# A change to a kernel

A Trainium2 kernel in Tile for eight cores. Each change is traced through the code before it is run; then its result is given, and at the end why.

## The inputs

From the reference program:

~~~python
kernel_name = 'mk_adaln_d1_jaxref_r8_846b46'
_drawn_inputs = setup_float32
def setup_float32(seed: int=0):
    np.random.seed(seed)
    _w = jnp.asarray
    def _L0_attn_setup():
        import jax, jax.numpy as jnp
        import numpy as np
        N_FILTERS = 128
        N_HEADS = 16
        key = jax.random.key(0)
        k1, k2, k3 = jax.random.split(key, 3)
        x = jax.random.normal(k1, (8, 128, N_FILTERS), dtype=jnp.float32)
        w_qkv = jax.random.normal(k2, (N_FILTERS, N_FILTERS * 3), dtype=jnp.float32) * (0.02 / N_FILTERS) ** 0.5
        w_out = jax.random.normal(k3, (N_FILTERS, N_FILTERS), dtype=jnp.float32) * (0.02 / N_FILTERS) ** 0.5
        return {'x': x, 'w_qkv': w_qkv, 'w_out': w_out}
    _L0_attn_in = _L0_attn_setup()
    def _L0_ffn_setup():
        import jax, jax.numpy as jnp
        import numpy as np
        TOP_K = 2
        EPS = 1e-20
        def _moe(x, w_router, w_gate, w_up, w_down):
            B, S, D = x.shape
            E = w_router.shape[1]
            xf = x.reshape(-1, D)
            T = xf.shape[0]
            scores = jax.nn.softmax(xf @ w_router, axis=-1)
            topk_w, topk_idx = jax.lax.top_k(scores, TOP_K)
            topk_w = topk_w / (jnp.sum(topk_w, axis=-1, keepdims=True) + EPS)
            comb = jnp.zeros((T, E), dtype=xf.dtype).at[jnp.arange(T)[:, None], topk_idx].set(topk_w)
            g = jnp.einsum('td,edh->eth', xf, w_gate)
            u = jnp.einsum('td,edh->eth', xf, w_up)
            h = jax.nn.silu(g) * u
            out_e = jnp.einsum('eth,ehd->etd', h, w_down)
            y = jnp.einsum('etd,te->td', out_e, comb)
            return y.reshape(B, S, D)
        key = jax.random.key(0)
        ks = jax.random.split(key, 5)
        B, S, D, E, H = (2, 256, 128, 8, 176)
        sd = 1.0 / np.sqrt(D)
        sh = 1.0 / np.sqrt(H)
        return {'x': jax.random.normal(ks[0], (B, S, D), dtype=jnp.float32), 'w_router': jax.random.normal(ks[1], (D, E), dtype=jnp.float32) * sd, 'w_gate': jax.random.normal(ks[2], (E, D, H), dtype=jnp.float32) * sd, 'w_up': jax.random.normal(ks[3], (E, D, H), dtype=jnp.float32) * sd, 'w_down': jax.random.normal(ks[4], (E, H, D), dtype=jnp.float32) * sh}
    _L0_ffn_in = _L0_ffn_setup()
    _L0_c = _w((lambda *s: np.random.randn(*s).astype(np.float32) * 0.05)(8, 128))
    _L0_wmod = _w((lambda *s: np.random.randn(*s).astype(np.float32) * 0.05)(128, 6 * 128) * 128 ** (-0.5))
    _d = {'L0_attn_x': _L0_attn_in['x'], 'L0_attn_w_qkv': _L0_attn_in['w_qkv'], 'L0_attn_w_out': _L0_attn_in['w_out'], 'L0_ffn_w_router': _L0_ffn_in['w_router'], 'L0_ffn_w_gate': _L0_ffn_in['w_gate'], 'L0_ffn_w_up': _L0_ffn_in['w_up'], 'L0_ffn_w_down': _L0_ffn_in['w_down'], 'L0_c': _L0_c, 'L0_wmod': _L0_wmod}
    _x0 = _d['L0_attn_x']
    _d['L0_attn_x'] = jax.random.normal(jax.random.fold_in(jax.random.key(0), 1), (8, 512, 128), dtype=_x0.dtype)
    del _x0
    return _d
def setup_float32(seed=0):
    import zlib
    import numpy as np
    out = dict(_drawn_inputs(seed))
    spreads = {}
    factors = {'L0_attn_w_qkv': 22.25, 'L0_attn_w_out': 22.821}
    for name, (base, spread) in spreads.items():
        noise = np.random.default_rng([zlib.crc32(name.encode()), seed]).standard_normal(out[name].shape)
        drawn = base * np.exp(spread * noise) if base else spread * noise
        out[name] = jnp.asarray(drawn.astype(out[name].dtype))
    for name, factor in factors.items():
        out[name] = (out[name] * factor).astype(out[name].dtype)
    return out
def setup_inputs():
    return {k: jnp.asarray(v).astype(jnp.bfloat16) for k, v in setup_float32(0).items()}
~~~

## The kernel

This version passes the check below.

~~~python
from contextlib import ExitStack
import concourse.bass as bass
from concourse import mybir
F32 = mybir.dt.float32
BF16 = mybir.dt.bfloat16
ACT = mybir.ActivationFunctionType
OP = mybir.AluOpType
PSUM = bass.MemoryType.PSUM
N = 512
D = 128
H = 16
E = 8
HID = 176
NJ = E * HID // 128
EPS = 1e-5
SCALE = 128.0 ** -0.5
def input_shard_spec():
    mesh = ("core_a", "core_b", "hbm")
    return {"L0_attn_x": (mesh, None, None), "L0_c": (mesh, None)}
def pieces():
    out = []
    for j in range(NJ):
        lo, hi = j * 128, (j + 1) * 128
        for e in range(lo // HID, (hi - 1) // HID + 1):
            a, b = max(lo, e * HID), min(hi, (e + 1) * HID)
            out.append((j, e, a - lo, b - lo, a - e * HID, b - e * HID))
    return out
def kernel(tc, ins, outs):
    nc = tc.nc
    x_d, c_d = ins["L0_attn_x"], ins["L0_c"]
    out = outs[0]
    with ExitStack() as st:
        cp = st.enter_context(tc.tile_pool(name="const", bufs=1))
        wk = st.enter_context(tc.tile_pool(name="work", bufs=2))
        pp = st.enter_context(tc.tile_pool(name="probs", bufs=3))
        ps_s = st.enter_context(tc.tile_pool(name="ps_s", bufs=2, space=PSUM))
        ps_av = st.enter_context(tc.tile_pool(name="ps_av", bufs=1, space=PSUM))
        ps_m = st.enter_context(tc.tile_pool(name="ps_m", bufs=3, space=PSUM))
        xs = cp.tile([128, 4, D], BF16, name="xs")
        nc.sync.dma_start(out=xs[:], in_=x_d[0].rearrange("(j p) d -> p j d", p=128))
        cT = cp.tile([128, 1], BF16, name="cT")
        nc.scalar.dma_start(out=cT[:], in_=c_d[:, :].rearrange("o k -> k o"))
        wmod = cp.tile([128, 6 * D], BF16, name="wmod")
        nc.scalar.dma_start(out=wmod[:], in_=ins["L0_wmod"][:, :])
        wqkv = cp.tile([128, 3 * D], BF16, name="wqkv")
        nc.sync.dma_start(out=wqkv[:], in_=ins["L0_attn_w_qkv"][:, :])
        wo = cp.tile([128, D], BF16, name="wo")
        nc.sync.dma_start(out=wo[:], in_=ins["L0_attn_w_out"][:, :])
        wr = cp.tile([128, E], BF16, name="wr")
        nc.sync.dma_start(out=wr[:], in_=ins["L0_ffn_w_router"][:, :])
        wg = cp.tile([128, E, HID], BF16, name="wg")
        nc.sync.dma_start(out=wg[:], in_=ins["L0_ffn_w_gate"].rearrange("e d h -> d e h"))
        wu = cp.tile([128, E, HID], BF16, name="wu")
        nc.sync.dma_start(out=wu[:], in_=ins["L0_ffn_w_up"].rearrange("e d h -> d e h"))
        wd = cp.tile([128, NJ, D], BF16, name="wd")
        nc.sync.dma_start(
            out=wd[:],
            in_=ins["L0_ffn_w_down"].rearrange("e h d -> (e h) d").rearrange("(j p) d -> p j d", p=128),
        )
        ident = cp.tile([128, 128], BF16, name="ident")
        nc.gpsimd.memset(ident[:], 1.0)
        nc.gpsimd.affine_select(out=ident[:], in_=ident[:], pattern=[[-1, 128]], compare_op=OP.is_equal,
                                fill=0.0, base=0, channel_multiplier=1)
        mask = cp.tile([128, 8], F32, name="mask")
        nc.gpsimd.memset(mask[:], 1.0)
        nc.gpsimd.affine_select(out=mask[:], in_=mask[:], pattern=[[-8, 8]], compare_op=OP.is_ge,
                                fill=0.0, base=0, channel_multiplier=1)
        nc.gpsimd.affine_select(out=mask[:], in_=mask[:], pattern=[[8, 8]], compare_op=OP.is_ge,
                                fill=0.0, base=7, channel_multiplier=-1)
        ind = cp.tile([128, 8], F32, name="ind")
        nc.gpsimd.memset(ind[:], 1.0)
        nc.gpsimd.affine_select(out=ind[:], in_=ind[:], pattern=[[-1, 8]], compare_op=OP.is_equal,
                                fill=0.0, base=-64, channel_multiplier=1)
        nhalf = cp.tile([128, 4], F32, name="nhalf")
        nc.gpsimd.memset(nhalf[:], -0.5)
        epst = cp.tile([128, 1], F32, name="epst")
        nc.gpsimd.memset(epst[:], EPS)
        P = pieces()
        wuz = cp.tile([128, len(P), 128], BF16, name="wuz")
        nc.gpsimd.memset(wuz[:], 0.0)
        vt = cp.tile([128, 4, H, 9], BF16, name="vt")
        nc.gpsimd.memset(vt[:], 1.0)
        qT = cp.tile([128, 2, N], BF16, name="qT")
        nc.gpsimd.memset(qT[:], 0.0)
        kT = cp.tile([128, 2, N], BF16, name="kT")
        nc.gpsimd.memset(kT[:], 0.0)
        tc_ = cp.tile([128, 1], F32, name="tc_")
        nc.scalar.activation(out=tc_[:], in_=cT[:], func=ACT.Tanh, scale=0.5)
        ch = cp.tile([128, 1], F32, name="ch")
        nc.gpsimd.tensor_scalar(out=ch[:], in0=cT[:], scalar1=0.5, scalar2=None, op0=OP.mult)
        s1 = cp.tile([128, 128], BF16, name="s1")
        nc.scalar.activation(out=s1[:], in_=tc_[:].to_broadcast([128, 128]), func=ACT.Identity, scale=ch[:], bias=ch[:])
        pmod = ps_m.tile([128, 512], F32, tag="m", name="pmod")
        for j in range(6):
            nc.tensor.matmul(pmod[:, j:j + 1], lhsT=wmod[:, j * D:(j + 1) * D], rhs=s1[:, 0:1], start=True, stop=True)
        for i, j in enumerate((2, 5)):
            nc.tensor.matmul(pmod[:, 128 * (i + 1):128 * (i + 2)], lhsT=s1[:], rhs=wmod[:, j * D:(j + 1) * D],
                             start=True, stop=True)
        st1 = cp.tile([128, 4, 6], F32, name="st1")
        mv1 = cp.tile([128, 4, 2], F32, name="mv1")
        for t in range(4):
            nc.vector.bn_stats(out=st1[:, t, :], in_=xs[:, t, :])
        for t in range(4):
            nc.vector.bn_aggr(out=mv1[:, t, :], in_=st1[:, t, :])
        sd1 = cp.tile([128, 4], F32, name="sd1")
        nc.scalar.activation(out=sd1[:], in_=mv1[:, :, 1], func=ACT.Sqrt, bias=epst[:], scale=1.0)
        modT = cp.tile([128, 6], F32, name="modT")
        nc.vector.tensor_copy(out=modT[:], in_=pmod[:, 0:6])
        m1 = cp.tile([128, 6], F32, name="m1")
        nc.vector.tensor_scalar(out=m1[:], in0=modT[:], scalar1=1.0, scalar2=None, op0=OP.add)
        rs1 = cp.tile([128, 4], F32, name="rs1")
        nc.vector.reciprocal(out=rs1[:], in_=sd1[:])
        xn = cp.tile([128, 4, D], BF16, name="xn1")
        ptr = ps_m.tile([128, 512], BF16, tag="m", name="ptr")
        for t in range(4):
            nc.vector.tensor_scalar(out=xn[:, t, :], in0=xs[:, t, :], scalar1=mv1[:, t, 0:1], scalar2=rs1[:, t:t + 1],
                                    op0=OP.subtract, op1=OP.mult)
            nc.tensor.transpose(ptr[:, t * 128:(t + 1) * 128], xn[:, t, :], ident[:])
        hT = cp.tile([128, N], BF16, name="hT")
        nc.vector.tensor_scalar(out=hT[:, 0:256], in0=ptr[:, 0:256], scalar1=m1[:, 1:2], scalar2=modT[:, 0:1],
                                op0=OP.mult, op1=OP.add)
        nc.scalar.activation(out=hT[:, 256:512], in_=ptr[:, 256:512], func=ACT.Identity, scale=m1[:, 1:2],
                             bias=modT[:, 0:1])
        pq = ps_s.tile([128, 1024], F32, tag="s", name="pq")
        pk = ps_s.tile([128, 1024], F32, tag="s", name="pk")
        for hf in range(2):
            nc.tensor.matmul(pk[0:64, hf * 512:(hf + 1) * 512], lhsT=wqkv[:, D + hf * 64:D + (hf + 1) * 64], rhs=hT[:],
                             start=True, stop=True)
            nc.tensor.matmul(pq[0:64, hf * 512:(hf + 1) * 512], lhsT=wqkv[:, hf * 64:(hf + 1) * 64], rhs=hT[:],
                             start=True, stop=True)
        pv = ps_m.tile([128, 512], F32, tag="m", name="pv")
        for t in range(4):
            nc.tensor.matmul(pv[:, t * 128:(t + 1) * 128], lhsT=hT[:, t * 128:(t + 1) * 128], rhs=wqkv[:, 2 * D:3 * D],
                             start=True, stop=True)
        km = cp.tile([128, H, N], BF16, name="km")
        def mask_k(eng, h):
            eng.tensor_scalar(out=km[:, h, :], in0=kT[:, h // 8, :], scalar1=mask[:, h % 8:h % 8 + 1],
                              scalar2=ind[:, h % 8:h % 8 + 1], op0=OP.mult, op1=OP.add)
        nc.vector.tensor_copy(out=kT[0:64, 0, :], in_=pk[0:64, 0:512])
        nc.scalar.copy(out=qT[0:64, 0, :], in_=pq[0:64, 0:512])
        mask_k(nc.vector, 0)
        mask_k(nc.vector, 1)
        nc.scalar.copy(out=qT[0:64, 1, :], in_=pq[0:64, 512:1024])
        nc.vector.tensor_copy(out=kT[0:64, 1, :], in_=pk[0:64, 512:1024])
        mask_k(nc.vector, 2)
        mask_k(nc.gpsimd, 3)
        nc.vector.tensor_copy(out=vt[:, :, :, 0:8], in_=pv[:].rearrange("p (t h e) -> p t h e", t=4, h=H))
        for h in range(4, H):
            mask_k(nc.vector if h % 2 else nc.gpsimd, h)
        gab = cp.tile([128, 256], F32, name="gab")
        sgn = cp.tile([128, 256], F32, name="sgn")
        nc.vector.tensor_scalar(out=sgn[:], in0=pmod[:, 128:384], scalar1=0.0, scalar2=2.0, op0=OP.is_ge, op1=OP.mult)
        nc.vector.tensor_scalar(out=gab[:], in0=pmod[:, 128:384], scalar1=-1.0, scalar2=None, op0=OP.mult)
        nc.vector.scalar_tensor_tensor(out=gab[:], in0=gab[:], scalar=0.25, in1=pmod[:, 128:384], op0=OP.max, op1=OP.max)
        nc.vector.scalar_tensor_tensor(out=gab[:], in0=sgn[:], scalar=-1.0, in1=gab[:], op0=OP.add, op1=OP.mult)
        wog = cp.tile([128, D], BF16, name="wog")
        nc.gpsimd.tensor_tensor(out=wog[:], in0=wo[:], in1=gab[:, 0:128], op=OP.mult)
        for i, (j, e, a, b, ha, hb) in enumerate(P):
            nc.gpsimd.tensor_copy(out=wuz[:, i, a:b], in_=wu[:, e, ha:hb])
        gbh = cp.tile([128, 128], F32, name="gbh")
        nc.gpsimd.tensor_scalar(out=gbh[:], in0=gab[:, 128:256], scalar1=0.5, scalar2=None, op0=OP.mult)
        wdg = cp.tile([128, NJ, D], BF16, name="wdg")
        nc.gpsimd.tensor_tensor(out=wdg[:], in0=wd[:], in1=gbh[:].unsqueeze(1).to_broadcast([128, NJ, D]), op=OP.mult)
        wgf = wg[:].rearrange("p e h -> p (e h)")
        ysb = cp.tile([128, 4, D], BF16, name="ysb")
        C = 128
        HG = 2
        def attention(ci):
            q0 = ci * C
            av = ps_av.tile([128, H, 9], F32, tag="av", name="av")
            for g in range(H // HG):
                s = ps_s.tile([128, HG, 4, C], F32, tag="s", name="s")
                for i in range(HG):
                    h = g * HG + i
                    for kb in range(4):
                        nc.tensor.matmul(s[:, i, kb, :], lhsT=km[:, h, kb * 128:(kb + 1) * 128],
                                         rhs=qT[:, h // 8, q0:q0 + C], start=True, stop=True)
                p = pp.tile([128, HG, 4, C], BF16, tag="p", name="p")
                nc.scalar.activation(out=p[:], in_=s[:], func=ACT.Exp, scale=SCALE)
                for i in range(HG):
                    h = g * HG + i
                    for kb in range(4):
                        nc.tensor.matmul(av[:, h, :], lhsT=p[:, i, kb, :], rhs=vt[:, kb, h, :],
                                         start=(kb == 0), stop=(kb == 3))
            return av
        def project(ci, av):
            rl = wk.tile([128, H, 1], F32, tag="rl", name="rl")
            nc.vector.reciprocal(out=rl[:], in_=av[:, :, 8:9])
            o = wk.tile([128, H, 8], BF16, tag="o", name="o")
            nc.vector.tensor_tensor(out=o[:], in0=av[:, :, 0:8], in1=rl[:].to_broadcast([128, H, 8]), op=OP.mult)
            po = ps_m.tile([128, C], BF16, tag="m", name="po")
            nc.tensor.transpose(po[:], o[:].rearrange("p h e -> p (h e)"), ident[:])
            oT = wk.tile([128, C], BF16, tag="oT", name="oT")
            nc.vector.tensor_copy(out=oT[:], in_=po[:])
            pa = ps_m.tile([128, D], F32, tag="m", name="pa")
            nc.tensor.matmul(pa[:], lhsT=oT[:], rhs=wog[:], start=True, stop=True)
            x1 = wk.tile([128, D], F32, tag="x1", name="x1")
            nc.vector.tensor_tensor(out=x1[:], in0=pa[:], in1=xs[:, ci, :], op=OP.add)
            st_ = wk.tile([128, 6], F32, name="st2", tag="st2")
            mv = wk.tile([128, 2], F32, name="mv2", tag="mv2")
            nc.vector.bn_stats(out=st_[:], in_=x1[:])
            nc.vector.bn_aggr(out=mv[:], in_=st_[:])
            rs = wk.tile([128, 1], F32, name="rs2", tag="rs2")
            ve = wk.tile([128, 1], F32, name="ve2", tag="ve2")
            nc.vector.tensor_scalar(out=ve[:], in0=mv[:, 1:2], scalar1=EPS, scalar2=None, op0=OP.add)
            nc.gpsimd.tensor_tensor(out=rs[:], in0=ve[:], in1=nhalf[:, 0:1], op=OP.pow)
            xn2 = wk.tile([128, D], BF16, name="xn2", tag="xn2")
            nc.vector.tensor_scalar(out=xn2[:], in0=x1[:], scalar1=mv[:, 0:1], scalar2=rs[:], op0=OP.subtract, op1=OP.mult)
            pt = ps_m.tile([128, C], BF16, tag="m", name="pt")
            nc.tensor.transpose(pt[:], xn2[:], ident[:])
            h2 = wk.tile([128, C], BF16, tag="h2", name="h2")
            nc.vector.tensor_scalar(out=h2[:], in0=pt[:], scalar1=m1[:, 4:5], scalar2=modT[:, 3:4], op0=OP.mult, op1=OP.add)
            return x1, h2
        def moe(ci, x1, h2):
            pr = ps_m.tile([128, E], F32, tag="m", name="pr")
            nc.tensor.matmul(pr[:], lhsT=h2[:], rhs=wr[:], start=True, stop=True)
            top = wk.tile([128, 8], F32, tag="top", name="top")
            nc.vector.max(out=top[:], in_=pr[:])
            nm = wk.tile([128, 1], F32, tag="nm", name="nm")
            nc.vector.tensor_scalar(out=nm[:], in0=top[:, 0:1], scalar1=-1.0, scalar2=None, op0=OP.mult)
            ex = wk.tile([128, E], F32, tag="ex", name="ex")
            z = wk.tile([128, 1], F32, tag="z", name="z")
            nc.scalar.activation(out=ex[:], in_=pr[:], func=ACT.Exp, bias=nm[:], accum_out=z[:])
            es = wk.tile([128, E], F32, tag="es", name="es")
            s12 = wk.tile([128, 1], F32, tag="s12", name="s12")
            nc.vector.scalar_tensor_tensor(out=es[:], in0=pr[:], scalar=top[:, 1:2], in1=ex[:],
                                           op0=OP.is_ge, op1=OP.mult, accum_out=s12[:])
            sz = wk.tile([128, 1], F32, tag="sz", name="sz")
            nc.vector.scalar_tensor_tensor(out=sz[:], in0=z[:], scalar=1e-20, in1=s12[:], op0=OP.mult, op1=OP.add)
            nc.vector.reciprocal(out=sz[:], in_=sz[:])
            cb = wk.tile([128, E], BF16, tag="cb", name="cb")
            nc.vector.tensor_scalar(out=cb[:], in0=es[:], scalar1=sz[:], scalar2=None, op0=OP.mult)
            xe = wk.tile([128, E, C], BF16, tag="xe", name="xe")
            for e in range(0, E, 4):
                pb = ps_m.tile([128, 4, C], F32, tag="m", name="pb")
                for i in range(4):
                    nc.tensor.matmul(pb[:, i, :], lhsT=cb[:, e + i:e + i + 1].to_broadcast([128, 128]), rhs=ident[:],
                                     start=True, stop=True)
                nc.vector.tensor_tensor(out=xe[:, e:e + 4, :], in0=pb[:], in1=h2[:].unsqueeze(1).to_broadcast([128, 4, C]),
                                        op=OP.mult)
            hh = wk.tile([128, NJ, C], BF16, tag="hh", name="hh")
            JB = 2
            for j0 in range(0, NJ, JB):
                n = min(JB, NJ - j0)
                gu = ps_m.tile([128, 2, JB, C], F32, tag="m", name="gu")
                for i in range(n):
                    j = j0 + i
                    nc.tensor.matmul(gu[:, 0, i, :], lhsT=wgf[:, j * 128:(j + 1) * 128], rhs=h2[:], start=True, stop=True)
                    mine = [(i_, q[1]) for i_, q in enumerate(P) if q[0] == j]
                    for k, (i_, e) in enumerate(mine):
                        nc.tensor.matmul(gu[:, 1, i, :], lhsT=wuz[:, i_, :], rhs=xe[:, e, :], start=(k == 0),
                                         stop=(k == len(mine) - 1))
                tg = wk.tile([128, JB, C], BF16, tag="tg", name="tg", bufs=3)
                nc.scalar.activation(out=tg[:, 0:n], in_=gu[:, 0, 0:n], func=ACT.Tanh, scale=0.5)
                hg = wk.tile([128, JB, C], BF16, tag="hg", name="hg", bufs=3)
                nc.vector.scalar_tensor_tensor(out=hg[:, 0:n], in0=tg[:, 0:n], scalar=1.0, in1=gu[:, 0, 0:n],
                                               op0=OP.add, op1=OP.mult)
                nc.vector.tensor_tensor(out=hh[:, j0:j0 + n], in0=hg[:, 0:n], in1=gu[:, 1, 0:n], op=OP.mult)
            py = ps_m.tile([128, D], F32, tag="m", name="py")
            for j in range(NJ):
                nc.tensor.matmul(py[:], lhsT=hh[:, j, :], rhs=wdg[:, j, :], start=(j == 0), stop=(j == NJ - 1))
            nc.vector.tensor_tensor(out=ysb[:, ci, :], in0=py[:], in1=x1[:], op=OP.add)
        for ci in range(N // C):
            av = attention(ci)
            x1, h2 = project(ci, av)
            moe(ci, x1, h2)
        every = cp.tile([128, 8, 4 * D], BF16, name="every")
        with tc.collective(replica_groups=[list(range(8))], shared_outs=[every[:]], sems=1) as cc:
            (recv,) = cc.sems
            cc.remote_dma_broadcast_einops(every[:], ysb[:].rearrange("p j d -> p (j d)"), remote_sem=recv,
                                           repeat="R p f -> S p R f")
            cc.wait_inc(recv, 16, acquire=[every[:]])
        for r in range(8):
            eng = (nc.sync, nc.scalar)[r % 2]
            eng.dma_start(out=out[r].rearrange("(j p) d -> p j d", p=128),
                          in_=every[:, r, :].rearrange("p (j d) -> p j d", j=4))
~~~

## The check

Each version is built for the chip and then run in the instruction-level simulator with its race detector on. The run must end, and the outputs must be finite and agree with the reference within bounds. A version can fail by a data race, a semaphore race, a deadlock, NaN or inf, wrong values, a read of memory that it has not written, or a refusal by the build. The simulator fills memory that was never written with NaN and refuses most reads of bytes that still belong to an earlier tile. Tile gives a tile its slot at its first write; tiles of one tag take their slots in the order in which the code first writes them, while other ready work may be reordered; a deadlock over slots is found when the kernel is built.

## Change 1, to the kernel above

~~~diff
--- before.py
+++ after.py
@@ -37,7 +37,7 @@
         ps_av = st.enter_context(tc.tile_pool(name="ps_av", bufs=1, space=PSUM))
         ps_m = st.enter_context(tc.tile_pool(name="ps_m", bufs=3, space=PSUM))
         xs = cp.tile([128, 4, D], BF16, name="xs")
-        nc.sync.dma_start(out=xs[:], in_=x_d[0].rearrange("(j p) d -> p j d", p=128))
+        nc.sync.dma_start(out=xs[:], in_=x_d[0].rearrange("(p j) d -> p j d", p=128))
         cT = cp.tile([128, 1], BF16, name="cT")
         nc.scalar.dma_start(out=cT[:], in_=c_d[:, :].rearrange("o k -> k o"))
         wmod = cp.tile([128, 6 * D], BF16, name="wmod")
@@ -57,10 +57,16 @@
             out=wd[:],
             in_=ins["L0_ffn_w_down"].rearrange("e h d -> (e h) d").rearrange("(j p) d -> p j d", p=128),
         )
+        ET = mybir.EngineType
+        st.enter_context(tc.manual_schedule(engines={ET.PE, ET.Activation, ET.DVE, ET.Pool}))
+        junk = cp.tile([128, 512], BF16, name="junk")
+        nc.vector.memset(junk[:], 0.0)
         ident = cp.tile([128, 128], BF16, name="ident")
         nc.gpsimd.memset(ident[:], 1.0)
         nc.gpsimd.affine_select(out=ident[:], in_=ident[:], pattern=[[-1, 128]], compare_op=OP.is_equal,
                                 fill=0.0, base=0, channel_multiplier=1)
+        nhalf = cp.tile([128, 4], F32, name="nhalf")
+        nc.gpsimd.memset(nhalf[:], -0.5)
         mask = cp.tile([128, 8], F32, name="mask")
         nc.gpsimd.memset(mask[:], 1.0)
         nc.gpsimd.affine_select(out=mask[:], in_=mask[:], pattern=[[-8, 8]], compare_op=OP.is_ge,
@@ -71,127 +77,127 @@
         nc.gpsimd.memset(ind[:], 1.0)
         nc.gpsimd.affine_select(out=ind[:], in_=ind[:], pattern=[[-1, 8]], compare_op=OP.is_equal,
                                 fill=0.0, base=-64, channel_multiplier=1)
-        nhalf = cp.tile([128, 4], F32, name="nhalf")
-        nc.gpsimd.memset(nhalf[:], -0.5)
-        epst = cp.tile([128, 1], F32, name="epst")
-        nc.gpsimd.memset(epst[:], EPS)
         P = pieces()
+        qT = cp.tile([128, 2, N], BF16, name="qT")
+        nc.vector.memset(qT[64:128], 0.0)
+        kT = cp.tile([128, 2, N], BF16, name="kT")
+        nc.vector.memset(kT[64:128], 0.0)
         wuz = cp.tile([128, len(P), 128], BF16, name="wuz")
-        nc.gpsimd.memset(wuz[:], 0.0)
+        nc.vector.memset(wuz[:], 0.0)
         vt = cp.tile([128, 4, H, 9], BF16, name="vt")
-        nc.gpsimd.memset(vt[:], 1.0)
-        qT = cp.tile([128, 2, N], BF16, name="qT")
-        nc.gpsimd.memset(qT[:], 0.0)
-        kT = cp.tile([128, 2, N], BF16, name="kT")
-        nc.gpsimd.memset(kT[:], 0.0)
         tc_ = cp.tile([128, 1], F32, name="tc_")
         nc.scalar.activation(out=tc_[:], in_=cT[:], func=ACT.Tanh, scale=0.5)
         ch = cp.tile([128, 1], F32, name="ch")
         nc.gpsimd.tensor_scalar(out=ch[:], in0=cT[:], scalar1=0.5, scalar2=None, op0=OP.mult)
         s1 = cp.tile([128, 128], BF16, name="s1")
         nc.scalar.activation(out=s1[:], in_=tc_[:].to_broadcast([128, 128]), func=ACT.Identity, scale=ch[:], bias=ch[:])
+        warm = ps_s.tile([128, 512], F32, tag="s", name="warm")
+        for i in range(7):
+            nc.tensor.matmul(warm[:], lhsT=junk[:, 0:128], rhs=junk[:], start=True, stop=True)
         pmod = ps_m.tile([128, 512], F32, tag="m", name="pmod")
         for j in range(6):
             nc.tensor.matmul(pmod[:, j:j + 1], lhsT=wmod[:, j * D:(j + 1) * D], rhs=s1[:, 0:1], start=True, stop=True)
         for i, j in enumerate((2, 5)):
             nc.tensor.matmul(pmod[:, 128 * (i + 1):128 * (i + 2)], lhsT=s1[:], rhs=wmod[:, j * D:(j + 1) * D],
                              start=True, stop=True)
+        for i in range(3):
+            nc.tensor.matmul(warm[:], lhsT=junk[:, 0:128], rhs=junk[:], start=True, stop=True)
         st1 = cp.tile([128, 4, 6], F32, name="st1")
         mv1 = cp.tile([128, 4, 2], F32, name="mv1")
-        for t in range(4):
-            nc.vector.bn_stats(out=st1[:, t, :], in_=xs[:, t, :])
-        for t in range(4):
-            nc.vector.bn_aggr(out=mv1[:, t, :], in_=st1[:, t, :])
-        sd1 = cp.tile([128, 4], F32, name="sd1")
-        nc.scalar.activation(out=sd1[:], in_=mv1[:, :, 1], func=ACT.Sqrt, bias=epst[:], scale=1.0)
-        modT = cp.tile([128, 6], F32, name="modT")
-        nc.vector.tensor_copy(out=modT[:], in_=pmod[:, 0:6])
-        m1 = cp.tile([128, 6], F32, name="m1")
-        nc.vector.tensor_scalar(out=m1[:], in0=modT[:], scalar1=1.0, scalar2=None, op0=OP.add)
+        ve1 = cp.tile([128, 4], F32, name="ve1")
         rs1 = cp.tile([128, 4], F32, name="rs1")
-        nc.vector.reciprocal(out=rs1[:], in_=sd1[:])
+        for u in range(2):
+            for t in (2 * u, 2 * u + 1):
+                nc.vector.bn_stats(out=st1[:, t, :], in_=xs[:, t, :])
+            for t in (2 * u, 2 * u + 1):
+                nc.vector.bn_aggr(out=mv1[:, t, :], in_=st1[:, t, :])
+            sl = slice(2 * u, 2 * u + 2)
+            nc.vector.tensor_scalar(out=ve1[:, sl], in0=mv1[:, sl, 1], scalar1=EPS, scalar2=None, op0=OP.add)
+            nc.gpsimd.tensor_tensor(out=rs1[:, sl], in0=ve1[:, sl], in1=nhalf[:, sl], op=OP.pow)
         xn = cp.tile([128, 4, D], BF16, name="xn1")
         ptr = ps_m.tile([128, 512], BF16, tag="m", name="ptr")
+        modT = cp.tile([128, 6], F32, name="modT")
+        m1 = cp.tile([128, 6], F32, name="m1")
         for t in range(4):
+            if t == 2:
+                nc.vector.tensor_copy(out=modT[:], in_=pmod[:, 0:6])
+                nc.vector.tensor_scalar(out=m1[:], in0=modT[:], scalar1=1.0, scalar2=None, op0=OP.add)
             nc.vector.tensor_scalar(out=xn[:, t, :], in0=xs[:, t, :], scalar1=mv1[:, t, 0:1], scalar2=rs1[:, t:t + 1],
                                     op0=OP.subtract, op1=OP.mult)
             nc.tensor.transpose(ptr[:, t * 128:(t + 1) * 128], xn[:, t, :], ident[:])
+        pm = cp.tile([128, 256], F32, name="pm")
+        nc.scalar.copy(out=pm[:], in_=pmod[:, 128:384])
         hT = cp.tile([128, N], BF16, name="hT")
-        nc.vector.tensor_scalar(out=hT[:, 0:256], in0=ptr[:, 0:256], scalar1=m1[:, 1:2], scalar2=modT[:, 0:1],
+        nc.scalar.activation(out=hT[:, 0:256], in_=ptr[:, 0:256], func=ACT.Identity, scale=m1[:, 1:2],
+                             bias=modT[:, 0:1])
+        nc.vector.tensor_scalar(out=hT[:, 256:512], in0=ptr[:, 256:512], scalar1=m1[:, 1:2], scalar2=modT[:, 0:1],
                                 op0=OP.mult, op1=OP.add)
-        nc.scalar.activation(out=hT[:, 256:512], in_=ptr[:, 256:512], func=ACT.Identity, scale=m1[:, 1:2],
-                             bias=modT[:, 0:1])
-        pq = ps_s.tile([128, 1024], F32, tag="s", name="pq")
-        pk = ps_s.tile([128, 1024], F32, tag="s", name="pk")
-        for hf in range(2):
-            nc.tensor.matmul(pk[0:64, hf * 512:(hf + 1) * 512], lhsT=wqkv[:, D + hf * 64:D + (hf + 1) * 64], rhs=hT[:],
-                             start=True, stop=True)
-            nc.tensor.matmul(pq[0:64, hf * 512:(hf + 1) * 512], lhsT=wqkv[:, hf * 64:(hf + 1) * 64], rhs=hT[:],
-                             start=True, stop=True)
+        km = cp.tile([128, H, N], BF16, name="km")
+        def mask_k(h):
+            nc.vector.tensor_scalar(out=km[:, h, :], in0=kT[:, h // 8, :], scalar1=mask[:, h % 8:h % 8 + 1],
+                                    scalar2=ind[:, h % 8:h % 8 + 1], op0=OP.mult, op1=OP.add)
+        def project_qk(base, hf, name):
+            t = ps_m.tile([128, 512], F32, tag="m", name=name)
+            nc.tensor.matmul(t[0:64, :], lhsT=wqkv[:, base + hf * 64:base + (hf + 1) * 64], rhs=hT[:], start=True, stop=True)
+            return t
+        pk = project_qk(D, 0, "pk0")
+        nc.vector.tensor_copy(out=kT[0:64, 0, :], in_=pk[0:64, :])
+        pq = project_qk(0, 0, "pq0")
+        nc.scalar.copy(out=qT[0:64, 0, :], in_=pq[0:64, :])
+        mask_k(0)
+        mask_k(1)
         pv = ps_m.tile([128, 512], F32, tag="m", name="pv")
         for t in range(4):
             nc.tensor.matmul(pv[:, t * 128:(t + 1) * 128], lhsT=hT[:, t * 128:(t + 1) * 128], rhs=wqkv[:, 2 * D:3 * D],
                              start=True, stop=True)
-        km = cp.tile([128, H, N], BF16, name="km")
-        def mask_k(eng, h):
-            eng.tensor_scalar(out=km[:, h, :], in0=kT[:, h // 8, :], scalar1=mask[:, h % 8:h % 8 + 1],
-                              scalar2=ind[:, h % 8:h % 8 + 1], op0=OP.mult, op1=OP.add)
-        nc.vector.tensor_copy(out=kT[0:64, 0, :], in_=pk[0:64, 0:512])
-        nc.scalar.copy(out=qT[0:64, 0, :], in_=pq[0:64, 0:512])
-        mask_k(nc.vector, 0)
-        mask_k(nc.vector, 1)
-        nc.scalar.copy(out=qT[0:64, 1, :], in_=pq[0:64, 512:1024])
-        nc.vector.tensor_copy(out=kT[0:64, 1, :], in_=pk[0:64, 512:1024])
-        mask_k(nc.vector, 2)
-        mask_k(nc.gpsimd, 3)
-        nc.vector.tensor_copy(out=vt[:, :, :, 0:8], in_=pv[:].rearrange("p (t h e) -> p t h e", t=4, h=H))
-        for h in range(4, H):
-            mask_k(nc.vector if h % 2 else nc.gpsimd, h)
+        nc.gpsimd.memset(vt[:, :, :, 8:9], 1.0)
+        nc.scalar.copy(out=vt[:, :, :, 0:8], in_=pv[:].rearrange("p (t h e) -> p t h e", t=4, h=H))
+        C = 128
+        HG = 2
+        NG = H // HG
+        NC = N // C
+        ysb = cp.tile([128, 4, D], BF16, name="ysb")
+        wgf = wg[:].rearrange("p e h -> p (e h)")
         gab = cp.tile([128, 256], F32, name="gab")
         sgn = cp.tile([128, 256], F32, name="sgn")
-        nc.vector.tensor_scalar(out=sgn[:], in0=pmod[:, 128:384], scalar1=0.0, scalar2=2.0, op0=OP.is_ge, op1=OP.mult)
-        nc.vector.tensor_scalar(out=gab[:], in0=pmod[:, 128:384], scalar1=-1.0, scalar2=None, op0=OP.mult)
-        nc.vector.scalar_tensor_tensor(out=gab[:], in0=gab[:], scalar=0.25, in1=pmod[:, 128:384], op0=OP.max, op1=OP.max)
-        nc.vector.scalar_tensor_tensor(out=gab[:], in0=sgn[:], scalar=-1.0, in1=gab[:], op0=OP.add, op1=OP.mult)
         wog = cp.tile([128, D], BF16, name="wog")
-        nc.gpsimd.tensor_tensor(out=wog[:], in0=wo[:], in1=gab[:, 0:128], op=OP.mult)
-        for i, (j, e, a, b, ha, hb) in enumerate(P):
-            nc.gpsimd.tensor_copy(out=wuz[:, i, a:b], in_=wu[:, e, ha:hb])
         gbh = cp.tile([128, 128], F32, name="gbh")
-        nc.gpsimd.tensor_scalar(out=gbh[:], in0=gab[:, 128:256], scalar1=0.5, scalar2=None, op0=OP.mult)
         wdg = cp.tile([128, NJ, D], BF16, name="wdg")
-        nc.gpsimd.tensor_tensor(out=wdg[:], in0=wd[:], in1=gbh[:].unsqueeze(1).to_broadcast([128, NJ, D]), op=OP.mult)
-        wgf = wg[:].rearrange("p e h -> p (e h)")
-        ysb = cp.tile([128, 4, D], BF16, name="ysb")
-        C = 128
-        HG = 2
-        def attention(ci):
-            q0 = ci * C
-            av = ps_av.tile([128, H, 9], F32, tag="av", name="av")
-            for g in range(H // HG):
-                s = ps_s.tile([128, HG, 4, C], F32, tag="s", name="s")
-                for i in range(HG):
-                    h = g * HG + i
-                    for kb in range(4):
-                        nc.tensor.matmul(s[:, i, kb, :], lhsT=km[:, h, kb * 128:(kb + 1) * 128],
-                                         rhs=qT[:, h // 8, q0:q0 + C], start=True, stop=True)
-                p = pp.tile([128, HG, 4, C], BF16, tag="p", name="p")
-                nc.scalar.activation(out=p[:], in_=s[:], func=ACT.Exp, scale=SCALE)
-                for i in range(HG):
-                    h = g * HG + i
-                    for kb in range(4):
-                        nc.tensor.matmul(av[:, h, :], lhsT=p[:, i, kb, :], rhs=vt[:, kb, h, :],
-                                         start=(kb == 0), stop=(kb == 3))
-            return av
-        def project(ci, av):
+        sg, avs = {}, {}
+        def scores(G):
+            ci, g = divmod(G, NG)
+            s = ps_s.tile([128, HG, 4, C], F32, tag="s", name="s")
+            for i in range(HG):
+                h = g * HG + i
+                for kb in range(4):
+                    nc.tensor.matmul(s[:, i, kb, :], lhsT=km[:, h, kb * 128:(kb + 1) * 128],
+                                     rhs=qT[:, h // 8, ci * C:(ci + 1) * C], start=True, stop=True)
+            sg[G] = s
+        def probs(G):
+            p = pp.tile([128, HG, 4, C], BF16, tag="p", name="p")
+            nc.scalar.activation(out=p[:], in_=sg[G][:], func=ACT.Exp, scale=SCALE)
+            sg[G] = p
+        def values(G):
+            ci, g = divmod(G, NG)
+            if g == 0:
+                avs[ci] = ps_av.tile([128, H, 9], F32, tag="av", name="av")
+            for i in range(HG):
+                h = g * HG + i
+                for kb in range(4):
+                    nc.tensor.matmul(avs[ci][:, h, :], lhsT=sg[G][:, i, kb, :], rhs=vt[:, kb, h, :],
+                                     start=(kb == 0), stop=(kb == 3))
+        def finish(ci):
+            av = avs[ci]
             rl = wk.tile([128, H, 1], F32, tag="rl", name="rl")
             nc.vector.reciprocal(out=rl[:], in_=av[:, :, 8:9])
             o = wk.tile([128, H, 8], BF16, tag="o", name="o")
             nc.vector.tensor_tensor(out=o[:], in0=av[:, :, 0:8], in1=rl[:].to_broadcast([128, H, 8]), op=OP.mult)
+            yield
             po = ps_m.tile([128, C], BF16, tag="m", name="po")
             nc.tensor.transpose(po[:], o[:].rearrange("p h e -> p (h e)"), ident[:])
             oT = wk.tile([128, C], BF16, tag="oT", name="oT")
             nc.vector.tensor_copy(out=oT[:], in_=po[:])
+            yield
             pa = ps_m.tile([128, D], F32, tag="m", name="pa")
             nc.tensor.matmul(pa[:], lhsT=oT[:], rhs=wog[:], start=True, stop=True)
             x1 = wk.tile([128, D], F32, tag="x1", name="x1")
@@ -200,18 +206,19 @@
             mv = wk.tile([128, 2], F32, name="mv2", tag="mv2")
             nc.vector.bn_stats(out=st_[:], in_=x1[:])
             nc.vector.bn_aggr(out=mv[:], in_=st_[:])
-            rs = wk.tile([128, 1], F32, name="rs2", tag="rs2")
             ve = wk.tile([128, 1], F32, name="ve2", tag="ve2")
             nc.vector.tensor_scalar(out=ve[:], in0=mv[:, 1:2], scalar1=EPS, scalar2=None, op0=OP.add)
+            rs = wk.tile([128, 1], F32, name="rs2", tag="rs2")
             nc.gpsimd.tensor_tensor(out=rs[:], in0=ve[:], in1=nhalf[:, 0:1], op=OP.pow)
             xn2 = wk.tile([128, D], BF16, name="xn2", tag="xn2")
             nc.vector.tensor_scalar(out=xn2[:], in0=x1[:], scalar1=mv[:, 0:1], scalar2=rs[:], op0=OP.subtract, op1=OP.mult)
+            yield
+            yield
             pt = ps_m.tile([128, C], BF16, tag="m", name="pt")
             nc.tensor.transpose(pt[:], xn2[:], ident[:])
             h2 = wk.tile([128, C], BF16, tag="h2", name="h2")
             nc.vector.tensor_scalar(out=h2[:], in0=pt[:], scalar1=m1[:, 4:5], scalar2=modT[:, 3:4], op0=OP.mult, op1=OP.add)
-            return x1, h2
-        def moe(ci, x1, h2):
+            yield
             pr = ps_m.tile([128, E], F32, tag="m", name="pr")
             nc.tensor.matmul(pr[:], lhsT=h2[:], rhs=wr[:], start=True, stop=True)
             top = wk.tile([128, 8], F32, tag="top", name="top")
@@ -230,6 +237,8 @@
             nc.vector.reciprocal(out=sz[:], in_=sz[:])
             cb = wk.tile([128, E], BF16, tag="cb", name="cb")
             nc.vector.tensor_scalar(out=cb[:], in0=es[:], scalar1=sz[:], scalar2=None, op0=OP.mult)
+            yield
+            yield
             xe = wk.tile([128, E, C], BF16, tag="xe", name="xe")
             for e in range(0, E, 4):
                 pb = ps_m.tile([128, 4, C], F32, tag="m", name="pb")
@@ -238,6 +247,7 @@
                                      start=True, stop=True)
                 nc.vector.tensor_tensor(out=xe[:, e:e + 4, :], in0=pb[:], in1=h2[:].unsqueeze(1).to_broadcast([128, 4, C]),
                                         op=OP.mult)
+            yield
             hh = wk.tile([128, NJ, C], BF16, tag="hh", name="hh")
             JB = 2
             for j0 in range(0, NJ, JB):
@@ -246,6 +256,8 @@
                 for i in range(n):
                     j = j0 + i
                     nc.tensor.matmul(gu[:, 0, i, :], lhsT=wgf[:, j * 128:(j + 1) * 128], rhs=h2[:], start=True, stop=True)
+                for i in range(n):
+                    j = j0 + i
                     mine = [(i_, q[1]) for i_, q in enumerate(P) if q[0] == j]
                     for k, (i_, e) in enumerate(mine):
                         nc.tensor.matmul(gu[:, 1, i, :], lhsT=wuz[:, i_, :], rhs=xe[:, e, :], start=(k == 0),
@@ -256,14 +268,55 @@
                 nc.vector.scalar_tensor_tensor(out=hg[:, 0:n], in0=tg[:, 0:n], scalar=1.0, in1=gu[:, 0, 0:n],
                                                op0=OP.add, op1=OP.mult)
                 nc.vector.tensor_tensor(out=hh[:, j0:j0 + n], in0=hg[:, 0:n], in1=gu[:, 1, 0:n], op=OP.mult)
+                yield
             py = ps_m.tile([128, D], F32, tag="m", name="py")
             for j in range(NJ):
                 nc.tensor.matmul(py[:], lhsT=hh[:, j, :], rhs=wdg[:, j, :], start=(j == 0), stop=(j == NJ - 1))
             nc.vector.tensor_tensor(out=ysb[:, ci, :], in0=py[:], in1=x1[:], op=OP.add)
-        for ci in range(N // C):
-            av = attention(ci)
-            x1, h2 = project(ci, av)
-            moe(ci, x1, h2)
+        def opening():
+            mask_k(2)
+            mask_k(3)
+            pk1 = project_qk(D, 1, "pk1")
+            pq1 = project_qk(0, 1, "pq1")
+            nc.vector.tensor_copy(out=qT[0:64, 1, :], in_=pq1[0:64, :])
+            yield
+            mask_k(4)
+            mask_k(5)
+            nc.vector.tensor_copy(out=kT[0:64, 1, :], in_=pk1[0:64, :])
+            nc.gpsimd.tensor_scalar(out=sgn[:], in0=pm[:], scalar1=0.0, scalar2=2.0, op0=OP.is_ge, op1=OP.mult)
+            nc.gpsimd.tensor_scalar(out=sgn[:], in0=sgn[:], scalar1=-1.0, scalar2=None, op0=OP.add)
+            nc.gpsimd.tensor_tensor(out=gab[:], in0=pm[:], in1=sgn[:], op=OP.mult)
+            nc.gpsimd.tensor_scalar(out=gab[:], in0=gab[:], scalar1=0.25, scalar2=None, op0=OP.max)
+            nc.gpsimd.tensor_tensor(out=gab[:], in0=gab[:], in1=sgn[:], op=OP.mult)
+            nc.gpsimd.tensor_tensor(out=wog[:], in0=wo[:], in1=gab[:, 0:128], op=OP.mult)
+            nc.gpsimd.tensor_scalar(out=gbh[:], in0=gab[:, 128:256], scalar1=0.5, scalar2=None, op0=OP.mult)
+            for i, (j, e, a, b, ha, hb) in enumerate(P):
+                nc.gpsimd.tensor_copy(out=wuz[:, i, a:b], in_=wu[:, e, ha:hb])
+            nc.gpsimd.tensor_tensor(out=wdg[:], in0=wd[:], in1=gbh[:].unsqueeze(1).to_broadcast([128, NJ, D]), op=OP.mult)
+            yield
+            for h in range(6, H, 2):
+                mask_k(h)
+                mask_k(h + 1)
+                yield
+        scores(0)
+        side = [opening()]
+        def advance():
+            if side and next(side[0], 0) == 0:
+                side.pop(0)
+        for G in range(NC * NG):
+            probs(G)
+            advance()
+            if G == 0:
+                scores(1)
+            if G + 2 < NC * NG:
+                scores(G + 2)
+            values(G)
+            if G >= NG:
+                advance()
+            if G % NG == NG - 1:
+                side.append(finish(G // NG))
+        while side:
+            advance()
         every = cp.tile([128, 8, 4 * D], BF16, name="every")
         with tc.collective(replica_groups=[list(range(8))], shared_outs=[every[:]], sems=1) as cc:
             (recv,) = cc.sems
@@ -272,5 +325,5 @@
             cc.wait_inc(recv, 16, acquire=[every[:]])
         for r in range(8):
             eng = (nc.sync, nc.scalar)[r % 2]
-            eng.dma_start(out=out[r].rearrange("(j p) d -> p j d", p=128),
+            eng.dma_start(out=out[r].rearrange("(p j) d -> p j d", p=128),
                           in_=every[:, r, :].rearrange("p (j d) -> p j d", j=4))
~~~

### Trace

**Step 1. The hunks in order.**
- Load of `xs`: rows now grouped `"(p j) d -> p j d"`.
- `manual_schedule` for PE, Activation, DVE and Pool; a zeroed `junk` tile.
- `nhalf` moved up; `epst` removed; memsets of `qT`, `kT` (rows 64 to 127 only) and `wuz` on DVE; `vt` no longer filled with ones up front.
- `warm`, tag `s`, written by 7 and later 3 matmuls.
- LayerNorm by `pow` on Pool in two halves; `modT`/`m1` moved between xn trips; `pm` is an SBUF copy of `pmod[:, 128:384]`.
- Halves of `hT` swap engines; q and k go through tag `m` as four separate tiles; `mask_k` on DVE only.
- Attention split into `scores`, `probs`, `values`; projection and MoE become generator `finish`; late masks and weight folding become generator `opening`.
- Driver loop over 32 groups with `advance`; output rows rearranged `"(p j) d"`.

**Step 2. Row order.** With `(p j)`, tile t holds rows 4p+t. Every key block and every query block take the same order from `hT`, attention sums over all keys, and nothing in it depends on position. The store uses `out[r].rearrange("(p j) d -> p j d", p=128)`, the inverse of the load, for all eight ranks. The permutation cancels.

**Step 3. Memsets and LayerNorm.** Are the lower rows of `qT` and `kT` written? Rows 0 to 63 come from `kT[0:64, 0, :]` and `qT[0:64, 0, :]` copies, with half 1 in `opening`; rows 64 to 127 come from the DVE memsets. `vt` gets column 8 from `memset(vt[:, :, :, 8:9], 1.0)` and columns 0 to 7 from the ScalarE copy, both before `values(0)`. `rs1[:, sl]` takes `ve1` and `nhalf`, both SBUF, so the Pool operands are legal; the Trainium skill's PSUM page bars Pool from PSUM, and `pm` is what keeps the `sgn`/`gab` work in SBUF. `modT` and `m1` are written at t=2, before `hT`. `epst` has no remaining reader.

**Step 4. Gate arithmetic.** `sgn` becomes 2·(x≥0)−1; `gab` becomes x·sgn = |x|, then max with 0.25, then times sgn. This is the old value. It is finished in the second part of `opening`, before any `finish` uses `wog` or `wdg`.

**Step 5. PSUM slots.** Tag `s`: two slots of 4096 bytes, four banks; `av` one bank (16·9·4 = 576 bytes); tag `m` three banks; eight in all. In tag `m` the order is pmod, ptr, pk0, pq0, pv, pk1, pq1, then `finish`. pq0 needs pmod free: its readers `modT` and `pm` stand earlier. pv needs ptr free: both `hT` halves stand earlier. pk1 needs pk0 free and pq1 needs pq0 free; both copies stand earlier. For tag `s`: warm, s0, s1, s2; s1 takes warm's slot after its ten matmuls, and s2 needs `probs(0)`, which precedes it. No slot cycle shows here.

**Step 6. Generator count.** `next(side[0], 0) == 0` is false for a yielded None and true at exhaustion. `opening` has 2 + 5 yields (h = 6, 8, 10, 12, 14), so it yields at G = 0 to 6 and is popped at G=7. `finish(0)` is appended at the end of G=7; at G=8 its first part reads `avs[0]` before `values(8)` writes the next `av` into the single slot. `finish` has 8 + 6 yields, 15 advances to the pop; G = 8 to 15 give 16. So `finish(1)` also starts at G=16 before `values(16)`. The av slot closes.

**Step 7. Who writes `km` before each `scores`?** Before the loop: `mask_k(0)`, `mask_k(1)`, then `scores(0)` reads heads 0 and 1. Correct. `side = [opening()]` creates the generator but runs none of it.

Trip G=0: `probs(0)`; `advance()` runs `mask_k(2)`, `mask_k(3)`, pk1, pq1 and the `qT` copy, then stops at the first `yield`. `if G == 0: scores(1)` reads heads 2 and 3, which are written. Then `if G + 2 < NC * NG: scores(G + 2)` is 2 < 32, so `scores(2)` runs: ci=0, g=2, h = 4 and 5. It reads `km[:, 4, 0:128]` through `lhsT=km[:, h, kb * 128:(kb + 1) * 128]`. `mask_k(4)` and `mask_k(5)` stand after the first `yield`, and run only at G=1. Does any other line write `km[:, 4, :]` earlier? `km = cp.tile([128, H, N], BF16, name="km")` has no memset, and `mask_k` is its only writer. So none does.

Trip G=1: `probs(1)`; part two writes heads 4 and 5 and `kT` half 1; then `scores(3)` reads heads 6 and 7, whose masks run at G=2. Trip G=5: masks for 12 and 13 run, while `scores(7)` reads 14 and 15, written at G=6. Every group from 2 to 7 of chunk 0 is read one trip too early. Chunks 1 to 3 find all heads written.

**Step 8. Can dependency order save it?** Dependencies follow the traced order. The later `mask_k(4)` is a write after a read, so it is made to wait for `scores(2)`, not the reverse. This is therefore ordered and is no race. `manual_schedule` as named keeps written order on PE and on DVE, each for itself. The read meets bytes no instruction has written, in a `bufs=1` pool with its own slot, so NaN filling; it would pass through Exp into `p` and `av` and then into chunk 0's output if the read itself were not stopped.

**Step 9. Remaining places.** `gu` now issues all gate matmuls before the up groups; each accumulation group over k still finishes before the next `start`, so the bank-wide clearing of bits that the Trainium skill's PSUM page describes does not hit an open group. `wuz` is zeroed on DVE and then filled by Pool in `opening`, before `finish(0)`. Collective lines are unchanged.

**Step 10. Weighing.** One certain fault on every schedule: `scores(2)` reads `km` heads 4 and 5 before `mask_k` writes them. Its first symptom is a read of never-written memory; NaN downstream is the consequence and the second candidate for the reported failure. Everything else examined closes. The forecast is a failure at that read.

Verdict before the run: it reads memory that it has not written, or goes out of bounds (chance of passing: 4 in 100).

### Result

The version read memory that it had not written, or went out of bounds.

~~~text
concourse.bass_interp.WorkerFailure: Worker process crashed during simulation: 1 (exit code 1), 2 (exit code 1), 3 (exit code 1), 4 (exit code 1), 5 (exit code 1), 6 (exit code 1), 7 (exit code 1), 8 (exit code 1)
Worker 1 raised RuntimeError: Attempt to read data for sbuf tensor km_214 (id: 36) accessed memory that's uninitialized
(The other workers' errors are in this exception's `raised`, and on stderr.)
~~~

## Trying a fix

Step 7 found this: `km_214` is `km`, and worker 1's uninitialized read fits `scores(2)`, first of groups 2 to 7. A repair must run `opening` one part earlier. One `advance()` before the loop mends all six groups and keeps the two-group lead of `scores`.

~~~diff
--- before.py
+++ after.py
@@ -304,4 +304,5 @@
             if side and next(side[0], 0) == 0:
                 side.pop(0)
+        advance()
         for G in range(NC * NG):
             probs(G)
~~~

Trip G now masks heads 2G+4 and 2G+5, just what `scores(G + 2)` reads; `kT` half 1 is copied at G=0, before head 8 at G=2. `opening` ends at G=6 and `finish(0)` still starts at G=8. `pk1` and `pq1` keep their place in tag `m`, whose earlier readers stand before them. Memory use is unchanged. A second fault hidden by the early stop remains the main risk, and a small one. Chance of passing: 91 in 100.

The patched version passed the check.

The passed check confirms that the early reads of `km` in all six groups are gone; no run tested them one by one, and the patched version was not run on a chip. The patch cures the fault, because `opening` now fills each pair of heads before its `scores` call. It gives up the spacing of one part per trip at the start: parts one and two both stand before `scores(1)`. Running `opening` one part earlier was not the only repair: moving `mask_k(4)` and later masks one part forward inside `opening`, with the `kT` copy still before head 8, would also serve.

## Why change 1 failed

The rule comes from the code: before each `scores` call is issued, the parts of the generator run so far, with the masks before the loop, must have written the heads that the call reads. Tile cannot turn a later write into an earlier one. The original kernel was protected because it masked all 16 heads before `attention`.

On a chip the matmuls would take leftover SBUF bytes as keys, so chunk 0 would likely be wrong (not run).

The trace in hindsight. The forecast was right, and by the real cause. Step 7 decided it by setting `scores(2)` against the first `yield` and finding no other writer of `km`. Step 8 correctly ruled out a race. Recounted: `opening` yields 7 times; `finish` yields 8 + 6 = 14 times against 16 advances; the banks are 4 + 1 + 3 = 8; the last early read is in trip 5. Step 8 also rested on how `manual_schedule` behaves, whose definition is not printed, but the verdict does not need it. The message does not name the head. The patched version passed with one more `advance()` alone, so no second fault was hidden behind the first under this check.

To carry over. When work that fills a buffer is cut into generator parts and its reader is issued groups ahead, tabulate for each trip which slices the parts so far have written and which slices the look-ahead call reads, the first trip included.
